# A change to a kernel

A Trainium2 kernel in raw Bass. Each change is traced through the code before it is run; then its result is given, and at the end why.

## The inputs

The reference program's inputs, by name, type and shape:

~~~text
L0_attn_x: float32 [4, 2048, 256]
L0_attn_Wq: float32 [256, 256]
L0_attn_bq: float32 [256]
L0_attn_Wk: float32 [256, 256]
L0_attn_bk: float32 [256]
L0_attn_Wv: float32 [256, 256]
L0_attn_bv: float32 [256]
L0_attn_Wo: float32 [256, 256]
L0_attn_bo: float32 [256]
L0_ffn_w_gate: float32 [704, 256]
L0_ffn_w_up: float32 [704, 256]
L0_ffn_w_down: float32 [256, 704]
~~~

## The kernel

This version passes the check below. Parts that the changes do not touch are left out, as marked.

~~~python
from contextlib import ExitStack
import concourse.bass as bass
from concourse import mybir
ALU = mybir.AluOpType
ACT = mybir.ActivationFunctionType
AX = mybir.AxisListType
F32 = mybir.dt.float32
F32R = mybir.dt.float32r
BF16 = mybir.dt.bfloat16
U32 = mybir.dt.uint32
P = 128
B, N, D = 4, 2048, 256
HEADS, DH = 16, 16
BLK = 64
DC = D // P
FF = 704
FC = -(-FF // P)
FL = FF - (FC - 1) * P
QB = 16
SCALE = DH ** -0.5
# ... lines 21 to 30 left out
MAGIC = 1.5 * 2.0 ** 22
EXPONENT = 0x7F800000
SHORT = 1.0 - 2.0 ** -22
class Tile:
    def __init__(self, pair, c):
        self.n = pair * 2 + c
        self.half = pair + c // 2
        self.odd = c % 2
def wait(eng, sem, count):
    if not isinstance(count, int) or count > 0:
        eng.wait_ge(sem, count)
# ... lines 42 to 44 left out
def run_steps(eng, steps, lag, step):
# ... lines 46 to 48 left out
    with eng.Fori(fill // 2, steps // 2) as pair:
        for c in range(2):
            step(lambda k, c=c: Tile(pair, c - k))
    for s in range(steps, steps + lag):
        step(lambda k, s=s: Tile(0, s - k) if s - k < steps else None)
def each_of_block(a):
    return a.rearrange("p (b o) -> p b o", o=1).broadcast_to([a.shape[0], a.shape[1], QB])
# ... lines 56 to 60 left out
def project(nc, x, wq, bq, wk, bk, wv, bv, parts, v_scr):
# ... lines 62 to 64 left out
    SUB = TOK // P
    QK = 2 * DC
    with ExitStack() as ctx:
        sb = lambda n, s, d: ctx.enter_context(nc.sbuf_tensor("pr_" + n, s, d))
        ps = lambda n, s, d: ctx.enter_context(nc.psum_tensor("pr_" + n, s, d))
        sem = lambda n: ctx.enter_context(nc.semaphore("pr_" + n))
# ... lines 71 to 74 left out
        bias = sb("bias", [P, QK], F32)
        bvb = sb("bvb", [P, D], F32)
        x_in = sb("x_in", [P, 2, SUB, D], F32)
# ... lines 78 to 88 left out
        x_loaded = [sem(f"x_loaded{i}") for i in range(2)]
# ... lines 90 to 100 left out
        def _(sp):
            for i, w in enumerate((wq, wk, wv)):
                sp.dma_start(w_raw[:, i], w.rearrange("(c p) n -> p c n", p=P)).then_inc(w_in, 16)
            for i, b in enumerate((bq, bk)):
                for c in range(DC):
                    sp.dma_start(bias[:, DC * i + c:DC * i + c + 1],
                                 b[c * P:(c + 1) * P].rearrange("(p o) -> p o", o=1)).then_inc(w_in, 16)
            sp.dma_start(bvb[:], bv.rearrange("(o d) -> o d", o=1).broadcast_to([P, D])).then_inc(w_in, 16)
            def step(at):
                if t := at(0):
                    wait(sp, xT_done, t.n - 1)
                    sp.dma_start(x_in[:, t.odd], x_t[t.n]).then_inc(x_loaded[t.odd], 16)
# ... lines 113 to 133 left out
        def _(pool):
            make_identity(pool, ident, ident_ready)
            def step(at):
                if t := at(1):
                    wait(pool, stored[t.odd], t.half * 16 * STORES)
# ... lines 139 to 144 left out
        def _(pe):
            pe.wait_ge(ident_ready, 2)
            pe.wait_ge(w_lo_ready, 1)
            def step(at):
                if t := at(0):
                    pe.wait_ge(x_loaded[t.odd], t.half * 16 + 16)
                    wait(pe, xT_lo_done, t.n)
                    for c in range(DC):
                        for s in range(SUB):
                            last = pe.transpose(xT_ps[:, c, s * P:(s + 1) * P],
                                                x_in[:, t.odd, s, c * P:(c + 1) * P], ident[:])
                    last.then_inc(xT_done, 1)
                if t := at(1):
                    pe.wait_ge(xT_lo_done, t.n + 1)
                    hi, lo = xT_hi[:, t.odd], xT_lo[:, t.odd]
                    for c in range(QK):
                        wait(pe, rest_done, t.n * QK + c + 1 - QK)
                        cols = slice((c % DC) * P, (c % DC + 1) * P)
# ... lines 163 to 167 left out
                    wait(pe, v_added, t.n)
                    for s in range(SUB):
                        toks = slice(s * P, (s + 1) * P)
# ... lines 171 to 177 left out
        def _(act):
            act.wait_ge(w_in, 16 * W_LOADS)
            act.copy(w_hi[:], w_raw[:]).then_inc(w_hi_ready, 1)
            def step(at):
                if t := at(0):
                    act.wait_ge(xT_done, t.n + 1)
                    wait(act, v_done, t.n - 1)
                    act.copy(xT_hi[:, t.odd], xT_ps[:]).then_inc(xT_hi_done, 1)
                if t := at(1):
                    wait(act, stored[t.odd], t.half * 16 * STORES)
                    for c in range(QK):
                        act.wait_ge(qk_done, t.n * QK + c + 1)
                        act.activation(part[0][:, t.odd, c], qk_ps[:, c], ACT.Identity,
                                       bias=bias[:, c:c + 1]).then_inc(part0_done, 1)
# ... lines 192 to 196 left out
        def _(dve):
# ... lines 198 to 202 left out
            def step(at):
# ... lines 204 to 207 left out
                if t := at(1):
                    for c in range(QK):
                        dve.wait_ge(part0_done, t.n * QK + c + 1)
                        wait(dve, part2_done, t.n * QK + c + 1 - QK)
                        dve.scalar_tensor_tensor(rest[:, c], qk_ps[:, c], bias[:, c:c + 1],
                                                 part[0][:, t.odd, c], ALU.add, ALU.subtract
                                                 ).then_inc(rest_done, 1)
                    dve.wait_ge(v_done, t.n + 1)
                    wait(dve, stored[t.odd], t.half * 16 * STORES)
                    dve.tensor_tensor(v_out[:, t.odd], v_ps[:],
                                      bvb[:].rearrange("p (o d) -> p o d", o=1).broadcast_to([P, SUB, D]),
                                      ALU.add).then_inc(v_added, 1)
            run_steps(dve, TILES, 1, step)
def attend(nc, parts, v_scr, attn_scr):
# ... lines 222 to 239 left out
    with ExitStack() as ctx:
        sb = lambda n, s, d: ctx.enter_context(nc.sbuf_tensor("at_" + n, s, d))
        ps = lambda n, s, d: ctx.enter_context(nc.psum_tensor("at_" + n, s, d))
        sem = lambda n: ctx.enter_context(nc.semaphore("at_" + n))
# ... lines 244 to 299 left out
        def preset_buffer(eng, i):
# ... lines 301 to 306 left out
            for n, (dst, value) in enumerate(writes):
                if n:
                    eng.wait_ge(buf_preset[i], n)
                eng.memset(dst, value).then_inc(buf_preset[i], 1)
        @block.sync
        def _(sp):
            def load_qk(g, buf):
                wait(sp, exp_full, (g - BUFS + 1) * BU)
                for dst, side, which in ((qs[buf], 0, Q_PART), (ks[buf][:, :, BLK:BLK + N], 1, K_PART)):
                    for s, part in enumerate(which):
                        sp.dma_start(dst[s * DH:(s + 1) * DH],
# ... lines 318 to 322 left out
                sp.dma_start(qs[buf][SROWS:SROWS + MROWS],
                             zero[:].rearrange("r (o n) -> r o n", o=1).broadcast_to([MROWS, GH, N])
                             ).then_inc(qk_in[buf], 16)
            def load_v(g):
                wait(sp, v_built, V_BUILDS * g)
# ... lines 328 to 374 left out
        def _(pool):
# ... lines 376 to 383 left out
            def build(g, buf):
                pool.wait_ge(v_in, (g + 1) * 16 * V_LOADS)
                wait(pool, pv_done, (g - BUFS + 1) * CH)
                for tiles in (slice(0, CP * 2), slice(CP * 2, PAIRS + 1)):
                    pool.tensor_tensor(vals[buf][:, tiles, :, 0:DH],
                                       v_raw[:, tiles].rearrange("p t (j d) -> p t j d", j=GH),
                                       one[:].rearrange("p (a b o) -> p a b o", a=1, b=1
                                                        ).broadcast_to([P, tiles.stop - tiles.start, GH, DH]),
                                       ALU.mult).then_inc(v_built, 1)
            def clear(a, keep):
                base, mult = (BLK - 1, -1) if keep == "low" else (-BLK, 1)
                pool.affine_select(out=a, in_=a, compare_op=ALU.is_ge, fill=0.0, base=base,
                                   pattern=[[0, a.shape[1]], [0, BLK]],
                                   channel_multiplier=mult).then_inc(cornered, 1)
            def corners(g, c):
                pool.wait_ge(exp_done, g * BU + GH * (c + 2))
                pool.tensor_tensor(tick[:, c + 1:c + 2], one[:], one[:], ALU.mult)
# ... lines 401 to 414 left out
        def _(pe):
            pe.wait_ge(ident_ready, 2)
            def max_unit(g, buf, turn, v):
# ... lines 418 to 422 left out
                wait(pe, max_taken, g * AU + v - 1)
                out = max_ps[v % 2]
                q, k = qs[buf][:, j], ks[buf][:, j, BLK:BLK + N]
                if w < 8:
                    for i in range(2):
                        p = 2 * w + i
                        for half in range(2):
                            rows = slice(half * BLK, (half + 1) * BLK)
                            qb = 2 * p + half
# ... lines 432 to 439 left out
                else:
                    for half in range(2):
                        first = half * (N // 2) + (w - 8) * 512
                        last = pe.matmul(out[half * BLK:(half + 1) * BLK, :], q[:, 0:BLK],
                                         k[:, first:first + 512], start=True, stop=True)
                last.then_inc(max_full, 1)
            def exp_unit(g, buf, u):
# ... lines 447 to 450 left out
                wait(pe, exp_done, g * BU + u - 1)
# ... lines 452 to 463 left out
            def values(g, buf, c, first, until):
                terms = [(vals[buf], c * CP + off, prob[c % 2], slice(col, col + n), slice(query, query + n))
                         for off, col, query, n in TILES_OF_CHUNK]
                firsts = 0
                if c == 0:
                    firsts = E_TERMS
                    terms = [(vals[buf], t, prob0, slice((t - 1) * BLK, t * BLK), slice(0, BLK))
                             for t in range(1, PAIRS + 1)] + terms
                if first == 0:
                    wait(pe, o_copied, g * CH + c)
# ... lines 474 to 479 left out
                for n in range(first, until):
                    v, t, pr, src, dst = terms[n]
                    for j in range(GH):
                        last = pe.matmul(o_ps[32 * j:32 * j + VC, dst], v[:, t, j], pr[:, j, src],
# ... lines 484 to 486 left out
            def turn_values(g, c, has_next):
                pe.wait_ge(o_copied, g * CH + c + 1)
                wait(pe, normed, (g * CH + c) * 2)
# ... lines 490 to 494 left out
            def turn_maxima(g, buf):
                pe.wait_ge(max_taken, (g + 1) * AU)
                pe.wait_ge(m_split, g * SPLITS + 1)
                wait(pe, normed, g * CH * 2 - CH * 2)
# ... lines 499 to 504 left out
            def body(g, buf, turn, has_prev, ahead):
# ... lines 506 to 509 left out
                for u in range(BU):
# ... lines 511 to 513 left out
                    for which, v in max_units(u):
                        if which <= ahead:
                            max_unit(g + which, *((nbuf, nturn) if which == 1 else (nnbuf, nnturn)), v)
# ... lines 517 to 533 left out
        def _(act):
            def exponentiate(g, u):
                c, j = u // GH - 1, u % GH
                act.wait_ge(exp_full, g * BU + u + 1)
                if j == 0:
                    wait(act, pv_done, g * CH + (c - 1 if c >= 0 else 1 - CH))
                if c < 0:
                    act.activation(prob0[:, j], exp_ps[u % 2][:], ACT.Exp,
                                   scale=SCALE).then_inc(exp_done, 1)
                else:
                    act.activation(prob[c % 2][:, j], exp_ps[u % 2][:], ACT.Exp,
                                   scale=SCALE).then_inc(exp_done, 1)
            def copy_out(g, c):
                act.wait_ge(pv_done, g * CH + c + 1)
                wait(act, oT_done, g * CH + c - 1)
# ... lines 549 to 563 left out
        def _(dve):
# ... lines 565 to 568 left out
            def take_max(g, buf, v):
                j, w = v // 10, v % 10
                dve.wait_ge(max_full, g * AU + v + 1)
                if w < 8:
                    if v == 0:
                        wait(dve, mT_done, g - BUFS + 1)
# ... lines 575 to 585 left out
            def split_maxima(g):
                M = GH * PAIRS
                dve.wait_ge(mT_done, g + 1)
                wait(dve, m_in, g * 32)
                wait(dve, m0_in, g * 32)
                dve.tensor_scalar(m_hi[0:M], t_ps[0:M, 0:P], -1.0, None, ALU.mult).then_inc(m_split, 1)
# ... lines 592 to 594 left out
                dve.scalar_tensor_tensor(m_lo[0:M], t_ps[0:M, 0:P], -1.0, m_hi[0:M],
                                         ALU.mult, ALU.subtract).then_inc(m_split, 1)
                dve.tensor_scalar(m0_hi[M:M + GH], m0[M:M + GH], -1.0, None, ALU.mult).then_inc(m_split, 1)
                dve.wait_ge(m_split, g * SPLITS + 5)
                dve.scalar_tensor_tensor(m0_lo[M:M + GH], m0[M:M + GH], -1.0, m0_hi[M:M + GH],
                                         ALU.mult, ALU.subtract).then_inc(m_split, 1)
            def normalise(g, c):
# ... lines 602 to 605 left out
                wait(dve, attn_out[c], g * 16)
                dve.tensor_tensor(attn[:, c].rearrange("p t (j d) -> p t j d", j=GH), heads[:, :, :, 0:DH],
                                  rsum[:].rearrange("p t (j o) -> p t j o", o=1).broadcast_to([P, CP, GH, DH]),
                                  ALU.mult).then_inc(normed, 1)
# ... lines 610 to 615 left out
            def body(g, buf, turn, has_prev, ahead):
                for u in range(BU):
                    if ahead and u == MAXIMA_AT:
                        join_maxima(g + 1, (buf + 1) % BUFS)
                    for which, v in max_units(u):
                        if which <= ahead:
                            take_max(g + which, (buf + which) % BUFS, v)
# ... lines 623 to 630 left out
def finish(nc, x, wo, bo, w_gate, w_up, w_down, attn_scr, out):
    TILES = B * N // P
    XB, HB = D // QB, FF // QB
    NA = 512
    NB = FF - NA
    LN, QX, QH = 3, 5, 7
    with ExitStack() as ctx:
        sb = lambda n, s, d: ctx.enter_context(nc.sbuf_tensor("fi_" + n, s, d))
        ps = lambda n, s, d: ctx.enter_context(nc.psum_tensor("fi_" + n, s, d))
        sem = lambda n: ctx.enter_context(nc.semaphore("fi_" + n))
        ident = sb("ident", [P, P], F32)
        eps = sb("eps", [P, 1], F32)
        half = sb("half", [P, 1], F32)
# ... lines 644 to 647 left out
        wg_hi, wg_lo = sb("wg_hi", [P, DC, FF], F32R), sb("wg_lo", [P, DC, FF], F32R)
        wu_hi, wu_lo = sb("wu_hi", [P, DC, FF], F32R), sb("wu_lo", [P, DC, FF], F32R)
        wd_hi, wd_lo = sb("wd_hi", [P, FC, D], F32R), sb("wd_lo", [P, FC, D], F32R)
        with ExitStack() as wctx:
            wsb = lambda n, s, d: wctx.enter_context(nc.sbuf_tensor("wt_" + n, s, d))
            wsem = lambda n: wctx.enter_context(nc.semaphore("wt_" + n))
            GW = FC * D
            DW = DC * FF
            part = wsb("part", [P, 1], F32)
            raw = [wsb("raw_g", [P, GW], F32), wsb("raw_u", [P, GW], F32), wsb("raw_d", [P, DW], F32)]
            xn, pw, sm = wsb("xn", [P, GW], F32), wsb("pw", [P, GW], F32), wsb("sm", [P, 2, GW // QB], F32)
# ... lines 659 to 666 left out
            for src, hi, lo in ((0, wg_hi, wg_lo), (1, wu_hi, wu_lo)):
                for c in range(DC):
                    for r in range(FC):
                        rows = P if r < FC - 1 else FL
                        turns.append((src, r * D + c * P, P, rows, hi[:, c, r * P:r * P + rows],
                                      lo[:, c, r * P:r * P + rows]))
            for r in range(FC):
                for c in range(DC):
                    cols = P if r < FC - 1 else FL
                    turns.append((2, c * FF + r * P, cols, P, wd_hi[0:cols, r, c * P:(c + 1) * P],
                                  wd_lo[0:cols, r, c * P:(c + 1) * P]))
            @wblock.sync
            def _(sp):
# ... lines 680 to 686 left out
                sp.dma_start(wo_raw[:], wo.rearrange("(c p) n -> p c n", p=P)).then_inc(loaded, 16)
                sp.dma_start(bob[:], bo.rearrange("(o d) -> o d", o=1).broadcast_to([P, D])).then_inc(loaded, 16)
            @wblock.gpsimd
            def _(pool):
                for i in range(2):
                    pool.memset(raw[i][FL:P, (FC - 1) * D:], 0.0).then_inc(zeroed, 1)
                pool.wait_ge(zeroed, 2)
                pool.memset(half[:], -0.5).then_inc(zeroed, 1)
                pool.wait_ge(zeroed, 3)
                pool.memset(eps[:], EPS).then_inc(zeroed, 1)
                pool.wait_ge(zeroed, 4)
                pool.memset(part[:], 2.0 / P).then_inc(zeroed, 1)
                pool.wait_ge(zeroed, 5)
                make_identity(pool, ident, ready)
            @wblock.vector
            def _(dve):
                dve.wait_ge(loaded, 16 * 7)
                for w in range(3):
                    cols = GW if w < 2 else DW
                    nb = cols // QB
                    base = w * WQ
                    blocks = lambda a: a[:, 0:cols].rearrange("p (b q) -> p b q", q=QB)
                    wide = each_of_block
                    neg, rec = sm[:, 0, 0:nb], sm[:, 1, 0:nb]
                    if w:
                        dve.wait_ge(scaled, w)
                    dve.tensor_reduce(neg, blocks(raw[w]), AX.X, ALU.max,
                                      apply_absolute_value=True).then_inc(quant, 1)
                    dve.wait_ge(quant, base + 1)
                    dve.tensor_scalar(neg, neg, -1.0 / 6.0, -1e-12, ALU.mult, ALU.min).then_inc(quant, 1)
                    dve.wait_ge(quant, base + 2)
                    dve.reciprocal(rec, neg).then_inc(quant, 1)
                    dve.wait_ge(quant, base + 3)
                    dve.scalar_tensor_tensor(blocks(xn), blocks(raw[w]), -SHORT, wide(rec),
                                             ALU.mult, ALU.mult).then_inc(quant, 1)
                    dve.wait_ge(quant, base + 4)
                    dve.tensor_scalar(pw[:, 0:cols].bitcast(U32), xn[:, 0:cols].bitcast(U32), EXPONENT,
                                      None, ALU.bitwise_and).then_inc(quant, 1)
                    dve.wait_ge(quant, base + 5)
                    dve.tensor_scalar(pw[:, 0:cols], pw[:, 0:cols], 1.0, MAGIC, ALU.max,
                                      ALU.mult).then_inc(quant, 1)
                    dve.wait_ge(quant, base + 6)
                    dve.tensor_tensor(xn[:, 0:cols], xn[:, 0:cols], pw[:, 0:cols], ALU.add).then_inc(quant, 1)
                    dve.wait_ge(quant, base + 7)
                    dve.tensor_tensor(xn[:, 0:cols], pw[:, 0:cols], xn[:, 0:cols],
                                      ALU.subtract).then_inc(quant, 1)
                    dve.wait_ge(quant, base + 8)
                    dve.tensor_tensor(blocks(wq4[w]), blocks(xn), wide(neg), ALU.mult).then_inc(scaled, 1)
                dve.memset(wd_hi[FL:P, FC - 1].bitcast(F32), 0.0)
                dve.memset(wd_lo[FL:P, FC - 1].bitcast(F32), 0.0)
                dve.wait_ge(wo_hi_done, 4)
                dve.tensor_tensor(bo_hl[P // 2:], bob[P // 2:], bo_hi[P // 2:].bitcast(F32),
                                  ALU.subtract).then_inc(wo_lo_done, 1)
                dve.tensor_tensor(wo_lo[:], wo_raw[:], wo_hi[:].bitcast(F32),
                                  ALU.subtract).then_inc(wo_lo_done, 1)
                for n, (src, col, m, rows, hi, lo) in enumerate(turns):
                    dve.wait_ge(hi_done, n + 1)
                    dve.tensor_tensor(lo, tr_ps[n % 4][0:m, 0:rows], hi.bitcast(F32),
                                      ALU.subtract).then_inc(lo_done, 1)
            @wblock.scalar
            def _(act):
                act.wait_ge(loaded, 16 * 7)
                act.copy(wo_hi[:], wo_raw[:]).then_inc(wo_hi_done, 1)
                act.copy(bo_hi[:], bob[:]).then_inc(wo_hi_done, 1)
                act.copy(bo_hl[0:P // 2], bob[0:P // 2]).then_inc(wo_hi_done, 1)
                act.wait_ge(zeroed, 5)
                act.activation(spread[:], part[:].broadcast_to([P, P]), ACT.Copy).then_inc(wo_hi_done, 1)
                for n, (src, col, m, rows, hi, lo) in enumerate(turns):
                    act.wait_ge(turned, n + 1)
                    act.copy(hi, tr_ps[n % 4][0:m, 0:rows]).then_inc(hi_done, 1)
            @wblock.tensor
            def _(pe):
                pe.wait_ge(ready, 2)
                pe.wait_ge(scaled, 3)
                for n, (src, col, m, rows, hi, lo) in enumerate(turns):
                    if n >= 4:
                        pe.wait_ge(lo_done, n - 3)
                    pe.transpose(tr_ps[n % 4][0:m, 0:P], wq4[src][:, col:col + m], ident[:]).then_inc(turned, 1)
        a_in = sb("a_in", [P, 2, D], F32)
        x_in = sb("x_in", [P, 2, D], F32)
# ... lines 767 to 773 stand in the diff
        xn, xp, xm = sb("xn", [P, 2, D], F32), sb("xp", [P, 2, D], F32), sb("xm", [P, 2, D], F32)
        xq = sb("xq", [P, 2, D], F32)
        silu = sb("silu", [P, 2, FF], F32)
        h = sb("h", [P, 2, FF], F32)
        h_small = sb("h_small", [P, 2, 2, HB], F32)
        hn, hp, hm = sb("hn", [P, 2, FF], F32), sb("hp", [P, 2, FF], F32), sb("hm", [P, 2, FF], F32)
        hq = sb("hq", [P, 2, FC * P], F32)
        hT_hi, hT_lo = sb("hT_hi", [P, 2, FC, P], F32R), sb("hT_lo", [P, 2, FC, P], F32R)
        res2 = sb("res2", [P, 2, D], F32)
        y_out = sb("y_out", [P, 2, D], F32)
        magic = sb("magic", [P, 2], F32)
        ax_ps = ps("ax_ps", [P, 2 * DC, P], F32)
        wo_ps, down_ps = ps("wo_ps", [P, D], F32), ps("down_ps", [P, D], F32)
        g_ps, u_ps, gu_ps = ps("g_ps", [P, NA], F32), ps("u_ps", [P, NA], F32), ps("gu_ps", [P, 512], F32)
        hT_ps = ps("hT_ps", [P, 1024], F32)
        hT_view = hT_ps[:, 0:FC * P].rearrange("p (c n) -> p c n", n=P)
        preset = sem("preset")
        a_loaded = [sem(f"a_loaded{i}") for i in range(2)]
        x_loaded = [sem(f"x_loaded{i}") for i in range(2)]
# ... lines 793 to 800 stand in the diff
        hT_done, hT_hi_done, hT_lo_done = sem("hT_done"), sem("hT_hi_done"), sem("hT_lo_done")
        down_done = sem("down_done")
        stored = [sem(f"stored{i}") for i in range(2)]
        PRESETS = 3
        block = ctx.enter_context(nc.Block())
        x_t = x.rearrange("b (t p) d -> (b t) p d", p=P)
        out_t = out.rearrange("b (t p) d -> (b t) p d", p=P)
        a_t = attn_scr.rearrange("b g (t p) r -> b t p g r", p=P)
        PER = N // P
        LAG, XK = 11, 5
        def transposed(at):
            ta, tx = at(0), at(XK)
# ... lines 813 to 818 stand in the diff
                if t := at(0):
                    wait(sp, axT_done, t.n - 1)
                    wait_from(sp, ln1, t, 2, LN, 1)
                    sp.dma_start(a_in[:, t.odd].rearrange("p (g r) -> p g r", g=HG),
                                 a_t[t.n // PER, t.n % PER]).then_inc(a_loaded[t.odd], 16)
                    sp.dma_start(x_in[:, t.odd], x_t[t.n]).then_inc(x_loaded[t.odd], 16)
                if t := at(3):
                    sp.wait_ge(x1_done, t.n + 1)
                    sp.dma_start(x1_kept[:, t.n], x1[:, t.odd]).then_inc(kept[t.odd], 16)
                if t := at(LAG + 1):
                    sp.wait_ge(y_done, t.n + 1)
                    sp.dma_start(out_t[t.n], y_out[:, t.odd]).then_inc(stored[t.odd], 16)
            run_steps(sp, TILES, LAG + 1, step)
            for i in range(2):
                sp.wait_ge(stored[i], 16 * TILES // 2)
        @block.tensor
        def _(pe):
            def three(dst, left, right, first, last_):
                (lh, ll), (rh, rl) = left, right
                pe.matmul(dst, lh, rh, start=first, stop=False)
                pe.matmul(dst, ll, rh, start=False, stop=False)
                return pe.matmul(dst, lh, rl, start=False, stop=last_)
            pe.wait_ge(preset, PRESETS)
            def step(at):
                n, odd, chunks = transposed(at)
                if n is not None:
                    wait(pe, ax_lo_done, n)
                if t := at(0):
                    pe.wait_ge(a_loaded[t.odd], t.half * 16 + 16)
                    for c in range(DC):
                        last = pe.transpose(ax_ps[:, c], a_in[:, t.odd, c * P:(c + 1) * P], ident[:])
                if t := at(XK):
                    pe.wait_ge(xq_done, t.n + 1)
                    for c in range(DC):
                        last = pe.transpose(ax_ps[:, DC + c], xq[:, t.odd, c * P:(c + 1) * P], ident[:])
                if n is not None:
                    last.then_inc(axT_done, 1)
                if t := at(9):
                    pe.wait_ge(hq_done, t.n + 1)
                    wait(pe, hT_lo_done, t.n)
                    for c in range(FC):
                        last = pe.transpose(hT_view[:, c], hq[:, t.odd, c * P:(c + 1) * P], ident[:])
                    last.then_inc(hT_done, 1)
                if t := at(1):
                    pe.wait_ge(ax_lo_done, t.n + 1)
                    wait_from(pe, ln1, t, 1, LN, 1)
                    pe.matmul(wo_ps[:], spread[:], bo_hl[:], start=True, stop=False)
                    for c in range(DC):
                        last = three(wo_ps[:], (ax_hi[:, t.odd, c], ax_lo[:, t.odd, c]),
                                     (wo_hi[:, c], wo_lo[:, c]), False, c == DC - 1)
                    last.then_inc(wo_done, 1)
                if t := at(10):
                    pe.wait_ge(hT_lo_done, t.n + 1)
                    wait_from(pe, ln2, t, 1, LN, 1)
                    for c in range(FC):
                        last = three(down_ps[:], (hT_hi[:, t.odd, c], hT_lo[:, t.odd, c]),
                                     (wd_hi[:, c], wd_lo[:, c]), c == 0, c == FC - 1)
                    last.then_inc(down_done, 1)
                if t := at(6):
                    odd = (t.odd + XK) % 2
                    pe.wait_ge(ax_lo_done, t.n + XK + 1)
                    wait_from(pe, quant_h, t, 1, QH, 2)
                    for dst, hi, lo, cols in ((g_ps[:], wg_hi, wg_lo, slice(0, NA)),
                                              (u_ps[:], wu_hi, wu_lo, slice(0, NA)),
                                              (gu_ps[:, 0:NB], wg_hi, wg_lo, slice(NA, FF)),
                                              (gu_ps[:, NB:2 * NB], wu_hi, wu_lo, slice(NA, FF))):
                        for c in range(DC):
                            last = three(dst, (ax_hi[:, odd, DC + c], ax_lo[:, odd, DC + c]),
                                         (hi[:, c, cols], lo[:, c, cols]), c == 0, c == DC - 1)
                        last.then_inc(gate_up_done, 1)
            run_steps(pe, TILES, LAG, step)
# ... lines 890 to 903 stand in the diff
                act.activation(m_[:, t.odd], p_[:, t.odd], ACT.Relu, bias=magic[:, 0:1],
                               scale=MAGIC).then_inc(count, 1)
# ... lines 906 to 915 stand in the diff
                    act.activation(silu[:, t.odd, 0:NA], g_ps[:], ACT.Silu).then_inc(silu_done, 1)
                    act.wait_ge(gate_up_done, 4 * t.n + 4)
                    act.activation(silu[:, t.odd, NA:FF], gu_ps[:, 0:NB], ACT.Silu).then_inc(silu_done, 1)
                n, odd, chunks = transposed(at)
                if n is not None:
                    act.wait_ge(axT_done, n + 1)
                    if at(0):
                        wait(act, wo_done, n - 1)
                    elif at(2):
                        act.wait_ge(wo_done, TILES)
# ... lines 926 to 944 stand in the diff
        @block.gpsimd
        def _(pool):
            pool.memset(magic[:, 0:1], -MAGIC).then_inc(preset, 1)
# ... lines 948 to 962 stand in the diff
                pool.wait_ge(magic_done, 2 * t.n + 2)
                pool.tensor_tensor(n, m, n, ALU.add).then_inc(count, 1)
                pool.wait_ge(count, 2 * t.n + 1)
                pool.tensor_tensor(n, m, n, ALU.subtract).then_inc(count, 1)
                wait_from(pool, turned, t, 2, 1, later + 1)
                pool.wait_ge(count, 2 * t.n + 2)
# ... lines 969 to 978 stand in the diff
                    to_grid(t, hn, hm, hq[:, t.odd, 0:FF], h_small, magic_h, grid_h, 0, hT_done, hq_done)
            run_steps(pool, TILES, LAG, step)
        @block.vector
        def _(dve):
            blocks = lambda a: a.rearrange("p (b q) -> p b q", q=QB)
            def low(dst, turned, hi, hi_done, n, done):
                dve.wait_ge(hi_done, n + 1)
                dve.tensor_tensor(dst, turned, hi.bitcast(F32), ALU.subtract).then_inc(done, 1)
            def reduce_blocks(small, src, count):
                dve.tensor_reduce(small[:, 0], blocks(src), AX.X, ALU.max, apply_absolute_value=True
                                  ).then_inc(count, 1)
            def minus_scales(small, count, base):
                dve.wait_ge(count, base)
                dve.tensor_scalar(small[:, 0], small[:, 0], -1.0 / 6.0, -1e-12, ALU.mult, ALU.min
                                  ).then_inc(count, 1)
                dve.wait_ge(count, base + 1)
                dve.reciprocal(small[:, 1], small[:, 0]).then_inc(count, 1)
            def quotient(n_, src, small, count, base):
                dve.wait_ge(count, base)
                dve.scalar_tensor_tensor(blocks(n_), blocks(src), -SHORT, each_of_block(small[:, 1]),
                                         ALU.mult, ALU.mult).then_inc(count, 1)
            def power(n_, p_, count, base):
                dve.wait_ge(count, base)
# ... lines 1002 to 1062 stand in the diff
    v_scr = nc.dram_tensor("v_scr", [B, HG, N, GROWS], F32, kind="Internal").ap()
    attn_scr = nc.dram_tensor("attn_scr", [B, HG, N, GROWS], F32, kind="Internal").ap()
    project(nc, x, wq, bq, wk, bk, wv, bv, parts, v_scr)
    attend(nc, parts, v_scr, attn_scr)
    finish(nc, x, wo, bo, w_gate, w_up, w_down, attn_scr, out)
_INS = ['L0_attn_x', 'L0_attn_Wq', 'L0_attn_bq', 'L0_attn_Wk', 'L0_attn_bk', 'L0_attn_Wv', 'L0_attn_bv',
        'L0_attn_Wo', 'L0_attn_bo', 'L0_ffn_w_gate', 'L0_ffn_w_up', 'L0_ffn_w_down']
def kernel(**inputs):
    import numpy as _np
    import concourse.bacc as _bacc
    from concourse import mybir as _mybir
    from concourse.bass_utils import run_bass_kernel_spmd as _run
    nc = _bacc.Bacc("TRN2", target_bir_lowering=False, num_devices=1)
    arrays, args = {}, []
    for name in _INS:
        a = _np.ascontiguousarray(inputs[name])
        arrays[f"in_{name}_dram"] = a
        args.append(nc.dram_tensor(f"in_{name}_dram", a.shape, _mybir.dt.from_np(a.dtype), kind="ExternalInput").ap())
    out = nc.dram_tensor("out_dram", (B, N, D), _mybir.dt.float32, kind="ExternalOutput").ap()
    layer(nc, *args, out)
    r = _run(nc, [arrays], core_ids=[0])
    return r.results[0]["out_dram"]
~~~

## The check

Each version is built for the chip and then run in the instruction-level simulator with its race detector on. The run must end, and the outputs must be finite and agree with the reference within bounds. A version can fail by a data race, a semaphore race, a deadlock, NaN or inf, wrong values, a read of memory that it has not written, or a refusal by the build. The simulator fills memory that was never written with NaN and refuses most reads of bytes that still belong to an earlier tile.

## Change 1, to the kernel above

~~~diff
--- before.py
+++ after.py
@@ -767,7 +767,7 @@
         ax_hi, ax_lo = sb("ax_hi", [P, 2, 2 * DC, P], F32R), sb("ax_lo", [P, 2, 2 * DC, P], F32R)
         res1 = sb("res1", [P, 2, D], F32)
         stats = sb("stats", [P, 2, 2, 8], F32)
-        rstd = sb("rstd", [P, 2, 2, 3], F32)
+        root, less, shift = sb("root", [P, 2, 2], F32), sb("less", [P, 2, 2], F32), sb("shift", [P, 2, 2], F32)
         x1 = sb("x1", [P, 2, D], F32)
         x1_kept = sb("x1_kept", [P, TILES, D], F32)
         x_small = sb("x_small", [P, 2, 2, XB], F32)
@@ -793,8 +793,8 @@
         kept = [sem(f"kept{i}") for i in range(2)]
         axT_done, ax_hi_done, ax_lo_done = sem("axT_done"), sem("ax_hi_done"), sem("ax_lo_done")
         wo_done, ln1, ln2 = sem("wo_done"), sem("ln1"), sem("ln2")
-        less1, less2 = sem("less1"), sem("less2")
-        rstd1, rstd2, x1_done, y_done = sem("rstd1"), sem("rstd2"), sem("x1_done"), sem("y_done")
+        less_done, rooted = sem("less_done"), sem("rooted")
+        x1_done, y_done = sem("x1_done"), sem("y_done")
         quant_x, magic_x, grid_x, xq_done = sem("quant_x"), sem("magic_x"), sem("grid_x"), sem("xq_done")
         gate_up_done, silu_done = sem("gate_up_done"), sem("silu_done")
         quant_h, magic_h, grid_h, hq_done = sem("quant_h"), sem("magic_h"), sem("grid_h"), sem("hq_done")
@@ -813,6 +813,11 @@
             if ta:
                 return ta.n, ta.odd, slice(0, 2 * DC if tx else DC)
             return (tx.n + XK, (tx.odd + XK) % 2, slice(DC, 2 * DC)) if tx else (None, None, None)
+        def norms(at):
+            t1, t2 = at(2), at(LAG)
+            if t1:
+                return t1.n, t1.odd, slice(0, 2 if t2 else 1)
+            return (t2.n + LAG - 2, 1 - t2.odd, slice(1, 2)) if t2 else (None, None, None)
         @block.sync
         def _(sp):
             def step(at):
@@ -890,14 +895,10 @@
         @block.scalar
         def _(act):
             act.wait_ge(preset, PRESETS)
-            def less_mean(which, t, ln, less):
-                act.wait_ge(ln, t.n * LN + 3)
-                act.activation(rstd[:, which, t.odd, 1:2], stats[:, which, t.odd, 6:7], ACT.Copy,
-                               scale=-1.0).then_inc(less, 1)
-            def normalised(dst, src, which, t, rs, done):
-                act.wait_ge(rs, 3 * t.n + 3)
-                act.activation(dst, src, ACT.Identity, scale=rstd[:, which, t.odd, 0:1],
-                               bias=rstd[:, which, t.odd, 2:3]).then_inc(done, 1)
+            def normalised(dst, src, which, t, done):
+                slot = (t.odd + which) % 2
+                act.activation(dst, src, ACT.Identity, scale=root[:, slot, which:which + 1],
+                               bias=shift[:, slot, which:which + 1]).then_inc(done, 1)
             def magics(t, p_, m_, quant, per, count, used):
                 act.wait_ge(quant, t.n * per + per)
                 wait(act, used, t.n - 1)
@@ -906,10 +907,14 @@
                 act.wait_ge(count, 2 * t.n + 1)
                 act.activation(m_[:, t.odd], m_[:, t.odd], ACT.Identity, bias=magic[:, 1:2]).then_inc(count, 1)
             def step(at):
-                if t := at(2):
-                    less_mean(0, t, ln1, less1)
-                if t := at(11):
-                    less_mean(1, t, ln2, less2)
+                n, slot, which = norms(at)
+                if n is not None:
+                    if t := at(2):
+                        act.wait_ge(ln1, t.n * LN + LN)
+                    if t := at(LAG):
+                        act.wait_ge(ln2, t.n * LN + LN)
+                    act.activation(less[:, slot, which], stats[:, slot, which, 6], ACT.Copy,
+                                   scale=-1.0).then_inc(less_done, 1)
                 if t := at(7):
                     act.wait_ge(gate_up_done, 4 * t.n + 1)
                     wait_from(act, quant_h, t, 2, QH, 2)
@@ -926,19 +931,22 @@
                     if at(XK):
                         wait(act, gate_up_done, 4 * (n - XK - 1))
                     act.copy(ax_hi[:, odd, chunks], ax_ps[:, chunks]).then_inc(ax_hi_done, 1)
+                if t := at(3):
+                    magics(t, xp, xm, quant_x, QX, magic_x, xq_done)
                 if t := at(9):
                     act.wait_ge(hT_done, t.n + 1)
                     wait(act, down_done, t.n - 1)
                     act.copy(hT_hi[:, t.odd], hT_view).then_inc(hT_hi_done, 1)
+                n, slot, which = norms(at)
+                if n is not None:
+                    act.wait_ge(rooted, 3 * n + 3)
                 if t := at(2):
                     wait(act, kept[t.odd], t.half * 16)
                     wait_from(act, quant_x, t, 2, QX, 4)
-                    normalised(x1[:, t.odd], res1[:, t.odd], 0, t, rstd1, x1_done)
+                    normalised(x1[:, t.odd], res1[:, t.odd], 0, t, x1_done)
                 if t := at(11):
                     wait(act, stored[t.odd], t.half * 16)
-                    normalised(y_out[:, t.odd], res2[:, t.odd], 1, t, rstd2, y_done)
-                if t := at(3):
-                    magics(t, xp, xm, quant_x, QX, magic_x, xq_done)
+                    normalised(y_out[:, t.odd], res2[:, t.odd], 1, t, y_done)
                 if t := at(7):
                     magics(t, hp, hm, quant_h, QH, magic_h, hq_done)
             run_steps(act, TILES, LAG, step)
@@ -948,15 +956,22 @@
             pool.memset(magic[:, 1:2], MAGIC).then_inc(preset, 1)
             pool.memset(hq[:, :, FF:], 0.0).then_inc(preset, 1)
             pool.wait_ge(preset, PRESETS)
-            def inverse_root(which, t, ln, less, count):
-                root, times = rstd[:, which, t.odd, 0:1], rstd[:, which, t.odd, 2:3]
-                pool.wait_ge(ln, t.n * LN + 3)
-                pool.tensor_tensor(root, stats[:, which, t.odd, 7:8], eps[:], ALU.add).then_inc(count, 1)
-                pool.wait_ge(count, 3 * t.n + 1)
-                pool.tensor_tensor(root, root, half[:], ALU.pow).then_inc(count, 1)
-                pool.wait_ge(less, t.n + 1)
-                pool.wait_ge(count, 3 * t.n + 2)
-                pool.tensor_tensor(times, root, rstd[:, which, t.odd, 1:2], ALU.mult).then_inc(count, 1)
+            def inverse_root(at):
+                n, slot, which = norms(at)
+                if n is None:
+                    return
+                if t := at(2):
+                    pool.wait_ge(ln1, t.n * LN + LN)
+                if t := at(LAG):
+                    pool.wait_ge(ln2, t.n * LN + LN)
+                pair = lambda a: a[:].broadcast_to([P, which.stop - which.start])
+                r = root[:, slot, which]
+                pool.tensor_tensor(r, stats[:, slot, which, 7], pair(eps), ALU.add).then_inc(rooted, 1)
+                pool.wait_ge(rooted, 3 * n + 1)
+                pool.tensor_tensor(r, r, pair(half), ALU.pow).then_inc(rooted, 1)
+                pool.wait_ge(less_done, n + 1)
+                pool.wait_ge(rooted, 3 * n + 2)
+                pool.tensor_tensor(shift[:, slot, which], r, less[:, slot, which], ALU.mult).then_inc(rooted, 1)
             def to_grid(t, n_, m_, q_, small, magic_done, count, later, turned, done):
                 n, m = n_[:, t.odd], m_[:, t.odd]
                 blocks = lambda a: a.rearrange("p (b q) -> p b q", q=QB)
@@ -969,10 +984,7 @@
                 pool.tensor_tensor(blocks(q_), blocks(n), each_of_block(small[:, t.odd, 0]),
                                    ALU.mult).then_inc(done, 1)
             def step(at):
-                if t := at(2):
-                    inverse_root(0, t, ln1, less1, rstd1)
-                if t := at(11):
-                    inverse_root(1, t, ln2, less2, rstd2)
+                inverse_root(at)
                 if t := at(4):
                     to_grid(t, xn, xm, xq[:, t.odd], x_small, magic_x, grid_x, XK, axT_done, xq_done)
                 if t := at(8):
@@ -1002,61 +1014,64 @@
                 dve.tensor_scalar(p_.bitcast(U32), n_.bitcast(U32), EXPONENT, None,
                                   ALU.bitwise_and).then_inc(count, 1)
             def step(at):
-                if t := at(3):
-                    dve.wait_ge(x1_done, t.n + 1)
-                    wait(dve, xq_done, t.n - 1)
-                    reduce_blocks(x_small[:, t.odd], x1[:, t.odd], quant_x)
-                    minus_scales(x_small[:, t.odd], quant_x, t.n * QX + 1)
-                    quotient(xn[:, t.odd], x1[:, t.odd], x_small[:, t.odd], quant_x, t.n * QX + 3)
-                if t := at(7):
-                    dve.wait_ge(gate_up_done, 4 * t.n + 4)
-                    dve.wait_ge(silu_done, 2 * t.n + 1)
-                    dve.tensor_tensor(h[:, t.odd, 0:NA], silu[:, t.odd, 0:NA], u_ps[:],
-                                      ALU.mult).then_inc(quant_h, 1)
-                if t := at(3):
-                    wait(dve, magic_x, 2 * (t.n - 1))
-                    power(xn[:, t.odd], xp[:, t.odd], quant_x, t.n * QX + 4)
-                if t := at(7):
-                    dve.wait_ge(silu_done, 2 * t.n + 2)
-                    dve.tensor_tensor(h[:, t.odd, NA:FF], silu[:, t.odd, NA:FF], gu_ps[:, NB:2 * NB],
+                tx, th, t1, t2 = at(2), at(7), at(1), at(10)
+                if th:
+                    o, n = th.odd, th.n
+                    dve.wait_ge(gate_up_done, 4 * n + 4)
+                    dve.wait_ge(silu_done, 2 * n + 1)
+                    dve.tensor_tensor(h[:, o, 0:NA], silu[:, o, 0:NA], u_ps[:], ALU.mult).then_inc(quant_h, 1)
+                    dve.wait_ge(silu_done, 2 * n + 2)
+                    dve.tensor_tensor(h[:, o, NA:FF], silu[:, o, NA:FF], gu_ps[:, NB:2 * NB],
                                       ALU.mult).then_inc(quant_h, 1)
                 n, odd, chunks = transposed(at)
                 if n is not None:
                     low(ax_lo[:, odd, chunks], ax_ps[:, chunks], ax_hi[:, odd, chunks], ax_hi_done, n, ax_lo_done)
-                if t := at(7):
-                    dve.wait_ge(quant_h, t.n * QH + 2)
-                    wait(dve, hq_done, t.n - 1)
-                    reduce_blocks(h_small[:, t.odd], h[:, t.odd], quant_h)
-                    minus_scales(h_small[:, t.odd], quant_h, t.n * QH + 3)
-                    quotient(hn[:, t.odd], h[:, t.odd], h_small[:, t.odd], quant_h, t.n * QH + 5)
-                if t := at(1):
-                    dve.wait_ge(wo_done, t.n + 1)
-                    dve.wait_ge(x_loaded[t.odd], t.half * 16 + 16)
-                    wait(dve, x1_done, t.n - 1)
-                    dve.tensor_tensor(res1[:, t.odd], wo_ps[:], x_in[:, t.odd], ALU.add).then_inc(ln1, 1)
-                if t := at(7):
-                    wait(dve, magic_h, 2 * (t.n - 1))
-                    power(hn[:, t.odd], hp[:, t.odd], quant_h, t.n * QH + 6)
-                if t := at(1):
-                    dve.wait_ge(ln1, t.n * LN + 1)
-                    dve.bn_stats(stats[:, 0, t.odd, 0:6], res1[:, t.odd]).then_inc(ln1, 1)
-                if t := at(10):
-                    dve.wait_ge(down_done, t.n + 1)
-                    dve.wait_ge(kept[t.odd], t.half * 16 + 16)
-                    wait(dve, y_done, t.n - 1)
-                    dve.tensor_tensor(res2[:, t.odd], down_ps[:], x1_kept[:, t.n], ALU.add).then_inc(ln2, 1)
-                    dve.wait_ge(ln2, t.n * LN + 1)
-                    dve.bn_stats(stats[:, 1, t.odd, 0:6], res2[:, t.odd]).then_inc(ln2, 1)
-                if t := at(1):
-                    dve.wait_ge(ln1, t.n * LN + 2)
-                if t := at(10):
-                    dve.wait_ge(ln2, t.n * LN + 2)
+                if th:
+                    dve.wait_ge(quant_h, th.n * QH + 2)
+                    wait(dve, hq_done, th.n - 1)
+                    reduce_blocks(h_small[:, th.odd], h[:, th.odd], quant_h)
+                    minus_scales(h_small[:, th.odd], quant_h, th.n * QH + 3)
+                if t1:
+                    dve.wait_ge(wo_done, t1.n + 1)
+                    dve.wait_ge(x_loaded[t1.odd], t1.half * 16 + 16)
+                    wait(dve, x1_done, t1.n - 1)
+                    dve.tensor_tensor(res1[:, t1.odd], wo_ps[:], x_in[:, t1.odd], ALU.add).then_inc(ln1, 1)
+                if th:
+                    quotient(hn[:, th.odd], h[:, th.odd], h_small[:, th.odd], quant_h, th.n * QH + 5)
+                if t1:
+                    st1 = stats[:, t1.odd, 0]
+                    dve.wait_ge(ln1, t1.n * LN + 1)
+                    dve.bn_stats(st1[:, 0:6], res1[:, t1.odd]).then_inc(ln1, 1)
+                if th:
+                    wait(dve, magic_h, 2 * (th.n - 1))
+                    power(hn[:, th.odd], hp[:, th.odd], quant_h, th.n * QH + 6)
+                if t2:
+                    st2 = stats[:, 1 - t2.odd, 1]
+                    dve.wait_ge(down_done, t2.n + 1)
+                    dve.wait_ge(kept[t2.odd], t2.half * 16 + 16)
+                    wait(dve, y_done, t2.n - 1)
+                    dve.tensor_tensor(res2[:, t2.odd], down_ps[:], x1_kept[:, t2.n], ALU.add).then_inc(ln2, 1)
+                if t1:
+                    dve.wait_ge(ln1, t1.n * LN + 2)
                 if t := at(9):
                     low(hT_lo[:, t.odd], hT_view, hT_hi[:, t.odd], hT_hi_done, t.n, hT_lo_done)
-                if t := at(1):
-                    dve.bn_aggr(stats[:, 0, t.odd, 6:8], stats[:, 0, t.odd, 0:6]).then_inc(ln1, 1)
-                if t := at(10):
-                    dve.bn_aggr(stats[:, 1, t.odd, 6:8], stats[:, 1, t.odd, 0:6]).then_inc(ln2, 1)
+                if t1:
+                    dve.bn_aggr(st1[:, 6:8], st1[:, 0:6]).then_inc(ln1, 1)
+                if t2:
+                    dve.wait_ge(ln2, t2.n * LN + 1)
+                    dve.bn_stats(st2[:, 0:6], res2[:, t2.odd]).then_inc(ln2, 1)
+                    dve.wait_ge(ln2, t2.n * LN + 2)
+                if tx:
+                    dve.wait_ge(x1_done, tx.n + 1)
+                    wait(dve, xq_done, tx.n - 1)
+                    reduce_blocks(x_small[:, tx.odd], x1[:, tx.odd], quant_x)
+                if t2:
+                    dve.bn_aggr(st2[:, 6:8], st2[:, 0:6]).then_inc(ln2, 1)
+                if tx:
+                    minus_scales(x_small[:, tx.odd], quant_x, tx.n * QX + 1)
+                    quotient(xn[:, tx.odd], x1[:, tx.odd], x_small[:, tx.odd], quant_x, tx.n * QX + 3)
+                    wait(dve, magic_x, 2 * (tx.n - 1))
+                    power(xn[:, tx.odd], xp[:, tx.odd], quant_x, tx.n * QX + 4)
             run_steps(dve, TILES, LAG, step)
 def layer(nc, x, wq, bq, wk, bk, wv, bv, wo, bo, w_gate, w_up, w_down, out):
     parts = nc.dram_tensor("parts", [3, 2, B, DC, P, N], BF16, kind="Internal").ap()
~~~

### Trace

1. The diff, hunk by hunk.
   - SBUF: `rstd [P,2,2,3]` becomes `root`, `less` and `shift`, each `[P,2,2]`, 16 bytes per partition (48 before and after, padding aside).
   - Semaphores: `less1/less2/rstd1/rstd2` become `less_done` and `rooted`.
   - New `norms(at)` yields a count, a slot and a slice of norm kinds.
   - Scalar: `less_mean` becomes one merged copy; `normalised` indexes `root`/`shift`; the `rooted` wait comes before x1 and y; `magics` for x moves ahead of hT and the norms.
   - GpSimd: `inverse_root` handles one or two norms with `[P,1]` or `[P,2]` operands.
   - Vector: step order is rewritten; x quantisation moves from `at(3)` to `at(2)`; `stats` is indexed `[slot, which]`.

2. Are the numbers of `norms` consistent in start-up, loop and tail? At step s, `at(2)` is tile s-2 and `at(11)` is tile s-11.
   - s=2: n=0, slot 0, slice(0,1).
   - s=11: n=9, slot 1, slice(0,2); t2 is tile 0, so `1 - t2.odd` = 1, the same slot.
   - In the loop, n is the expression `pair*2 + c - 2`, and slot is a Python int.
   - TILES is 4*2048/128 = 64. At s=66 t1 is None and t2.n=55, so n=55+11-2=64; odd of 55 is 1, slot 0. At s=65 n was 63 with slot 1, so the sequence continues without a gap.
   - The last step, s=74, gives n=72 and tile 63. `less_done` rises by one and `rooted` by three each step, so `n + 1` and `3 * n + 3` match.

   The prologue of `run_steps` is left out; its lag argument is unchanged.

3. Do writers and readers of `stats` name the same bytes? Vector writes tile s-2 at its step s-1 into `stats[:, t1.odd, 0]`, slot parity of s. Tile s-11 at step s-1 is `t2 = at(10)` and goes to `stats[:, 1 - t2.odd, 1]`: odd(s-11) is 1-s%2, so slot s%2. The readers take `stats[:, slot, which, 6]` and `7` with slot s%2. `normalised` uses `(t.odd + which) % 2`: which=0 gives s%2, which=1 gives s%2 again. All agree, and both norm kinds have been written before the slice first includes them (which=1 at s=11, when tile 0 was aggregated at Vector step 10).

4. Are those reads ordered after the writes? Scalar and GpSimd each wait `ln1 >= t.n*LN + LN` and `ln2 >= t.n*LN + LN`. LN=3: the add, `bn_stats` and `bn_aggr` each increment once, so the third is the aggregate. Every reader holds its own wait. This closes.

5. Can `stats` be overwritten while still read? Tile m+2 writes kind 0 after `wait(dve, x1_done, t1.n - 1)`, that is m+1, so x1 of tile m is complete. That x1 came after `rooted >= 3*n+3`, whose last increment is the multiply after `less_done` and after the first two GpSimd operations. Both stats readers are therefore finished. Kind 1 uses `wait(dve, y_done, t2.n - 1)` the same way, and y sits behind the same `rooted` wait.

6. Can GpSimd overwrite `root` and `shift` while Scalar reads them? At step s it writes slot s%2, last read for x1 of tile s-4 and y of tile s-13. Its `ln1` wait for tile s-2 implies that Vector passed `x1_done >= s-3`, covering tile s-4. Its `ln2` wait for tile s-11 implies `y_done >= s-12`, covering tile s-13. From s=66 on only kind 1 is written, and only `ln2` is needed. For `less`, Scalar at step s-2 already waited for `rooted` after the multiply read that slot. Closed.

7. Are dependent GpSimd operations separated? The add is followed by `rooted >= 3*n+1`, the power by `3*n+2` before the multiply, and the multiply also waits `less_done`. The Trainium skill's GPSIMD page warns that consecutive Pool instructions are no barrier between cores; here each dependent pair has a wait. The engine touches SBUF only, and `pair(eps)` is `[P,1]` broadcast to `[P,1]` or `[P,2]`, matching the shapes of `r` and of the strided stats read. The Vector `bn_*` operands keep 6 and 2 columns.

8. Does Vector's new order keep its own dependencies?
   - Block h: two multiplies give `quant_h` 1 and 2; the reduce waits for 2, `minus_scales` for 3 and 4, `quotient` for 5, `power` for 6; total 7=QH.
   - Block x: reduce 1, scales 2 and 3, quotient 4, power 5=QX; waits 1 to 4 are in place.
   - `st1` waits `ln1` +1 before `bn_stats` and +2 before `bn_aggr`; `st2` has the same two waits.
   - `n` is reassigned by `transposed`, but later lines use `th.n`, so nothing stale is used.

9. Are x buffers safe one step earlier? Tile s-2 writes `x_small` after `xq_done >= s-3`, so tile s-4 has left GpSimd, freeing `x_small` and `xn`. `xp` is rewritten after `magic_x >= 2*(s-3)`, so both Scalar operations of tile s-4 are done. Scalar's x1 of tile s-2 waits for `quant_x` of tile s-4 at 4, the quotient's last read of x1, and for `kept`. `xm` is guarded by `xq_done`. No race here.

10. Is there a cycle at a middle step s?
   - Scalar's `less` needs Vector s-1. Silu of tile s-7 needs matmuls of step s-1. The ax copy needs the transposes of step s. `magics` x for tile s-3 needs `quant_x` finished at Vector s-1 and `xq_done` of tile s-5, from GpSimd s-1.
   - hT of tile s-9 needs the tensor engine's step s transposes, which need `hq_done` from GpSimd s-1.
   - `rooted` needs GpSimd's first work of step s: `ln1`, `ln2` of Vector s-1 plus `less`, already issued at the top of Scalar's step.
   - Vector step s waits for silu, ax_hi, hT_hi and then x1 of tile s-2, in the order in which Scalar produces them. `xq_done` for tile s-4 comes from GpSimd step s, fed by `magics` of Scalar s-1.
   - The tensor engine's gate/up at step s needs `quant_h` 2 of tile s-7, issued first on Vector, before any wait on that tensor work. Its `wo_ps` and `down_ps` waits need Vector s-1.
   - SP stores x1 of tile s-3 and y of tile s-12 from Scalar s-1.

   Every edge points backwards, or forward within an order that agrees across engines.

11. Is the first trip and the tail different? At s=2 Vector does `tx`= tile 0 and waits `x1_done >= 1`; Scalar produces it in step 2 after `rooted >= 3`, which needs `ln1 >= 3` from Vector step 1. At s=74, Vector has no `t2` (tile 64 is None), and y of tile 63 needs `ln2` from step 73. Both close.

12. Do PSUM accesses change? `gu_ps` is still read by Vector after `silu_done >= 2*n+2`, hence after Scalar's read. `ax_ps` and hT keep the Scalar-then-Vector handoff. The skill's PSUM page forbids two engines in one bank and quadrant at once. Tensor engine order is unchanged, and on Vector `wo_ps` is still read before `down_ps`. Their bank placement is not printed, but the diff adds no pairing between them.

13. Weighing: counts, slots, reuse and order close in every phase. The riskiest new access is the merged GpSimd write of `root[:, slot, which]` over values that Scalar read two steps earlier; it is closed by the `ln1`/`ln2` waits together with Vector's `x1_done`/`y_done` waits. The version is expected to pass; the remaining doubt is a builder rule on the small strided or broadcast operands.

Verdict before the run: it passes the check (chance of passing: 90 in 100).

### Result

The version passed the check.

## Why change 1 passed

A near version deadlocked:

~~~text
DeadlockException: Deadlock detected!
simulate(): machine quiescent with 8 timeline(s) still parked — deadlock:
  Core 0: ACT waits for PL, PL waits for DVE, DVE waits for ACT.
  The program has branches, so an instruction said to be still to come may never run.
  Core 0: ACT is stuck at I-12012 (EventSemaphore, just before kernel.py:933): fi_rooted (Sem169) is 0 and must be >= 3. PL I-12651 (TensorTensor, kernel.py:968) would add 1, but PL is stuck at it; 74 more instructions would add to it.
[cut]
~~~

From that version to this one:

~~~diff
--- before.py
+++ after.py
@@ -938,4 +938,5 @@
                     wait(act, down_done, t.n - 1)
                     act.copy(hT_hi[:, t.odd], hT_view).then_inc(hT_hi_done, 1)
+                n, slot, which = norms(at)
                 if n is not None:
                     act.wait_ge(rooted, 3 * n + 3)
~~~

The near version breaks at Scalar's wait for the norms. Its step sets `n, slot, which = norms(at)` at the top, but `n, odd, chunks = transposed(at)` then rebinds `n`. The passing version calls `norms(at)` again just before `act.wait_ge(rooted, 3 * n + 3)`, so that wait counts norm turns, and `n` is None until step 2.

Without that second call, `n` is still the transpose count. At step 0 it is 0, so Scalar waits for `rooted` of 3, two steps before any norm exists. The message shows exactly that: `fi_rooted` "is 0 and must be >= 3", with PL stuck at a TensorTensor that would add 1. Likely that is the first add of `inverse_root`, behind `pool.wait_ge(ln1, t.n * LN + LN)`. Vector reaches the `ln1` work of tile 0 at step 1, after `low(...)`, which waits for `ax_hi_done` of 2 from Scalar's own step 1. The printed part of the message does not name the waits of PL and DVE; it does give the ring ACT, PL, DVE, ACT.

The rule comes from the code and the message: an in-order stream must not wait for an increment that needs its own later work. With the second call, the one `rooted` wait that stands before x1 and y matches the three increments of each norm turn.

On a chip. No chip run of this version is shown, and a pass in the simulator leaves that open.

The trace in hindsight. Step 2 decided it with step 10: the norm count runs 0 to 72 without a gap, and `rooted` gains three each turn. The gap is that steps 2 and 10 take the `n` in Scalar's `rooted` wait to be the norm count without showing the second `norms(at)` call, although step 8 notices the same rebinding on Vector. Step 11 opens at s=2 and so passes over step 0, where the near version stops. Step 9's wait for "`quant_x` of tile s-4 at 4" rests on `wait_from`, whose body is left out; step 2 admits that the prologue is unprinted. The pass settles the doubt over strided and broadcast operands for the build and simulator.

To carry over. When a merged step keeps a turn count in a name that another helper also assigns, check which assignment reaches each semaphore wait, starting at step 0, where one count exists and the other is still None.
